# A change to a kernel

A Trainium2 kernel in raw Bass. Each change is traced through the code before it is run; then its result is given, and at the end why.

## The inputs

From the reference program:

~~~python
kernel_name = 'mk_vit_tower_cls_d1_tok_img768_r4_23d01a'
~~~

The reference program's inputs, by name, type and shape:

~~~text
x: float32 [64, 3, 112, 112]
cls_tok: float32 [1, 1, 192]
L0_tok_W: float32 [3840, 192]
L0_tok_b: float32 [192]
L0_tok_gamma: float32 [192]
L0_tok_beta: float32 [192]
L0_attn_Wq: float32 [192, 96]
L0_attn_Wk: float32 [192, 96]
L0_attn_Wv: float32 [192, 192]
L0_attn_Wgk1: float32 [192, 16]
L0_attn_Wgk2: float32 [16, 96]
L0_attn_bgk2: float32 [96]
L0_attn_Wg: float32 [192, 192]
L0_attn_o_norm_w: float32 [16]
L0_attn_Wo: float32 [192, 192]
L0_ffn_f_know: float32 [128, 192, 128]
L0_ffn_r_know: float32 [128, 128, 192]
L0_ffn_W_fk: float32 [192, 64]
L0_ffn_b_fk: float32 [64]
L0_ffn_W_rk: float32 [192, 64]
L0_ffn_b_rk: float32 [64]
L0_ffn_emb_fk: float32 [128, 64]
L0_ffn_emb_rk: float32 [128, 64]
~~~

## The kernel

This version passes the check below. Parts that the changes do not touch are left out, as marked.

~~~python
from contextlib import ExitStack
import numpy as np
import concourse.bass as bass
from concourse import mybir
from concourse.alu_op_type import AluOpType as ALU
ACT = mybir.ActivationFunctionType
F32, BF16 = mybir.dt.float32, mybir.dt.bfloat16
I32, U32, U16 = mybir.dt.int32, mybir.dt.uint32, mybir.dt.uint16
AX = mybir.AxisListType
EXP_LN_SET = 6
B, C, HW, PATCH = 64, 3, 112, 16
GRID = HW // PATCH
NPATCH = GRID * GRID
T = NPATCH + 1
D, KD, H = 192, 96, 12
HK, HV = KD // H, D // H
LR = 16
DH = D // 2
PAIRS = B // 2
ROWS = 2 * T
PROWS = 2 * NPATCH
WIN = PATCH + 2
HALF = WIN // 2
KC = C * WIN
XW = HW + 2
EPS = 1e-5
GATE_DIV = 16.0
CLAMP = 43.0 * GATE_DIV
NTOK = B * T
NTILE = NTOK // 128
NN, R, DS, TOPK = 128, 128, 64, 4
GQ = 4
MAXT = (NTOK * TOPK + NN * 127) // 128
NG = -(-MAXT // GQ)
NG += NG % 2
SLOTS = NG * GQ * 128
SH = ((1, 1), (2, 2), (2, 0), (0, 2), (0, 0))
def vit_kernel(nc, x, cls_tok, tok_W, tok_b, tok_gamma, tok_beta, Wq, Wk, Wv, Wgk1, Wgk2, bgk2, Wg,
               o_norm_w, Wo, f_know, r_know, W_fk, b_fk, W_rk, b_rk, emb_fk, emb_rk, out):
    h1_d = nc.dram_tensor("h1_d", [NTOK, D], F32, kind="Internal").ap()
    xs_d = nc.dram_tensor("xs_d", [SLOTS, D], F32, kind="Internal").ap()
    hp_d = nc.dram_tensor("hp_d", [SLOTS, R], F32, kind="Internal").ap()
    hs_d = nc.dram_tensor("hs_d", [SLOTS, R], F32, kind="Internal").ap()
    op_d = nc.dram_tensor("op_d", [SLOTS, D], F32, kind="Internal").ap()
    out_d = out.rearrange("b t d -> (b t) d")
    with ExitStack() as top:
        def sbt(name, shape, dt=F32):
            return top.enter_context(nc.sbuf_tensor(name, shape, dt))
        know = sbt("know", [128, NN * 2 * R])
        ident = sbt("ident", [128, 128])
        mhalf = sbt("mhalf", [128, 32])
        psum = [top.enter_context(nc.psum_tensor(f"bank{i}", [128, 512], F32)) for i in range(8)]
        sems = {}
        def S(name):
            if name not in sems:
                sems[name] = top.enter_context(nc.semaphore(name))
            return sems[name]
        def hold(eng, name, value, who):
            eng.wait_ge(S(name), value)
            eng.sem_inc(S(f"passed_{who}"), 1)
        K = dict(nc=nc, S=S, hold=hold, know=know, ident=ident, mhalf=mhalf, psum=psum, h1_d=h1_d, xs_d=xs_d,
                 hp_d=hp_d, hs_d=hs_d, op_d=op_d, out_d=out_d)
        part1(K, x, cls_tok, tok_W, tok_b, tok_gamma, tok_beta, Wq, Wk, Wv, Wgk1, Wgk2, bgk2, Wg, o_norm_w, Wo,
              f_know)
        part2(K, f_know, r_know, W_fk, b_fk, W_rk, b_rk, emb_fk, emb_rk)
NCHUNK = (PAIRS - 2) // 2
KCH = 5
NMASK = 9
TAIL = NCHUNK * KCH
def part1(K, x, cls_tok, tok_W, tok_b, tok_gamma, tok_beta, Wq, Wk, Wv, Wgk1, Wgk2, bgk2, Wg, o_norm_w, Wo,
          f_know):
    nc, know, ident, mhalf, psum = (K[k] for k in ("nc", "know", "ident", "mhalf", "psum"))
    h1_d, xs_d, hs_d = K["h1_d"], K["xs_d"], K["hs_d"]
    with ExitStack() as ctx:
        def sb(name, shape, dt=F32):
            return ctx.enter_context(nc.sbuf_tensor(name, shape, dt))
        S, hold = K["S"], K["hold"]
        tail0 = TAIL * 2 * R
        h_res = know[:, tail0:tail0 + PAIRS * D].rearrange("p (i d) -> p i d", d=D)
        gate = know[0:DH, tail0 + PAIRS * D:tail0 + PAIRS * (D + 2 * ROWS)].rearrange("p (i k c) -> p i k c", k=2, c=ROWS)
        stage = know[:, 0:5 * HALF * D].rearrange("p (s v e) -> p s v e", s=5, v=HALF)
        zeros = sb("zeros", [128, 512])
        weff = sb("weff", [2 * KC, HALF, D])
        raw = sb("raw", [KC, 2, GRID, XW])
        img = sb("img", [2 * KC, 2, 2, GRID, HW])
        wq = sb("wq", [DH, 2, KD]); wk = sb("wk", [DH, 2, KD])
        wgk = sb("wgk", [DH, 2, KD]); wgk1T = sb("wgk1T", [LR, 2, DH])
        wgk1 = sb("wgk1", [DH, 2, LR]); wgk2 = sb("wgk2", [LR, KD])
        wv = sb("wv", [DH, 2, D]); wg = sb("wg", [DH, 2, D]); wo = sb("wo", [DH, 2, D])
        onw = sb("onw", [DH, 1]); bgk = sb("bgk", [KD, 1])
        tokb = sb("tokb", [128, D]); gam = sb("gam", [128, D]); bet = sb("bet", [128, D])
        causal = sb("causal", [128, T])
        headm = sb("headm", [KD, H])
        carry = sb("carry", [KD, 2, T])
        s0 = sb("s0", [128, D]); st6 = sb("st6", [128, 2, 6]); mv = sb("mv", [128, 2, 2])
        rs0 = sb("rs0", [128, 1]); rs1 = sb("rs1", [128, 1]); ve = sb("ve", [128, 2])
        xn0 = sb("xn0", [128, D]); xg = sb("xg", [128, D]); xn = sb("xn", [ROWS, D])
        hnT = sb("hnT", [DH, 2, 2, 64])
        zz = sb("zz", [KD, ROWS]); mz = sb("mz", [KD, ROWS]); az = sb("az", [KD, ROWS]); ez = sb("ez", [KD, ROWS])
        lz = sb("lz", [KD, ROWS]); gl = sb("gl", [KD, 2, T]); gs = sb("gs", [KD, 2, T])
        dd = sb("dd", [KD, 2, T]); dc = sb("dc", [KD, 2, T]); eq = sb("eq", [KD, ROWS]); ek = sb("ek", [KD, ROWS])
        qt = sb("qt", [KD, 2, T]); kt = sb("kt", [KD, 2, 2, 64]); qx = sb("qx", [KD, 2, 2, H, T])
        vv = sb("vv", [128, 2, H, 2, HV]); att = sb("att", [128, 2, H, T])
        sq = sb("sq", [T, H * 2 * HV]); ms = sb("ms", [T, H * 2]); mse = sb("mse", [T, H * 2]); rso = sb("rso", [T, H * 2])
        on = sb("on", [T, 2, D]); eg = sb("eg", [DH, 2 * ROWS]); eg1 = sb("eg1", [DH, 2 * ROWS])
        sg = sb("sg", [DH, 2 * ROWS]); oT = sb("oT", [DH, 2, 2, ROWS])
        ps_tok, ps_T, ps_qkg, ps_vg, ps_sa, ps_sb, ps_o, ps_wo = psum
        block = ctx.enter_context(nc.Block())
        N, DEPTH = PAIRS, 4
        T0 = 6
        def ticks(eng, body):
            for t in range(T0):
                body(t, t % 2, lambda d, t=t: 0 <= t - d < N, t)
            with eng.Fori(0, (N - T0) // 2) as j:
                for u in range(2):
                    body(T0 + u + 2 * j, u, lambda d: True, T0)
            for t in range(N, N + DEPTH):
                body(t, t % 2, lambda d, t=t: 0 <= t - d < N, t)
        @block.sync
        def _(eng):
            eng.wait_ge(S("cleared"), 1)
            n = 0
            for s, (u0, v0) in enumerate(SH):
                for c in range(C):
                    wsrc = tok_W[(s * C + c) * PATCH * PATCH:(s * C + c + 1) * PATCH * PATCH, :].rearrange(
                        "(i j) e -> i j e", j=PATCH)
                    nlo = HALF - v0
                    p = c * WIN + u0
                    eng.dma_start(stage[p:p + PATCH, s, v0:HALF, :], wsrc[:, 0:nlo, :]).then_inc(S("w_in"), 16)
                    eng.dma_start(stage[KC + p:KC + p + PATCH, s, 0:PATCH - nlo, :],
                                  wsrc[:, nlo:PATCH, :]).then_inc(S("w_in"), 16)
                    n += 2
            assert n == 30
            xr = x.rearrange("b c (y u) w -> c u b y w", u=PATCH)
            def load_pair(i, u, first):
                if not first or i:
                    hold(eng, "img", i * 32, "sp")
                for b in range(2):
                    src = xr[:, :, bass.ds(i * 2 + b, 1), :, :]
                    for c in range(C):
                        p = c * WIN
                        eng.dma_start(raw[p + 1:p + 17, b, :, 1:1 + HW], src[c, :, 0]).then_inc(S("rows"), 16)
                    eng.dma_start(raw[0:KC:WIN, b, 1:GRID, 1:1 + HW],
                                  src[:, PATCH - 1, 0, 0:GRID - 1, :]).then_inc(S("rows"), 16)
                    eng.dma_start(raw[WIN - 1:KC:WIN, b, 0:GRID - 1, 1:1 + HW],
                                  src[:, 0, 0, 1:GRID, :]).then_inc(S("rows"), 16)
                hold(eng, "rows", i * 160 + 160, "sp")
                if not first:
                    hold(eng, "tok", i - 1, "sp")
                for half in range(2):
                    n = HW if half == 0 else XW - HALF
                    eng.dma_start(img[half * KC:(half + 1) * KC, u, :, :, 0:n],
                                  raw[:, :, :, half * HALF:half * HALF + n]).then_inc(S("img"), 16)
            eng.wait_ge(S("img_clear"), 2)
            load_pair(0, 0, True)
            load_pair(1, 1, True)
            eng.wait_ge(S("weff_done"), 1)
            eng.wait_ge(S("cst"), 9)
            pads = []
            for dst in (xs_d, hs_d):
                flat = dst.rearrange("(p r) d -> p (r d)", p=128)
                total = flat.shape[1]
                pads.append((flat, total, total // NCHUNK // 8 * 8))
            def clear(flat, at, n, m):
                eng.dma_start(flat[:, bass.ds(at, n * m)].rearrange("p (n m) -> p n m", n=n),
                              zeros[:, 0:m].unsqueeze(1).to_broadcast([128, n, m])).then_inc(S("zeroed"), 16)
            with eng.Fori(0, NCHUNK) as j:
                for u in range(2):
                    load_pair(2 * j + 2 + u, u, False)
                for half in range(2):
                    eng.dma_start(know[0:DH, bass.ds(j * (KCH * 2 * R), KCH * 2 * R)].rearrange(
                                      "p (n k r) -> p n k r", k=2, r=R)[:, :, half, :],
                                  f_know[bass.ds(j * KCH, KCH), half * DH:(half + 1) * DH, :].rearrange("n p r -> p n r")
                                  ).then_inc(S("know_in"), 16)
                for flat, total, per in pads:
                    clear(flat, j * per, 8, per // 8)
            for flat, total, per in pads:
                clear(flat, NCHUNK * per, 1, total - NCHUNK * per)
            eng.wait_ge(S("h1"), N)
            h1v = h1_d.rearrange("(i b t) d -> b t i d", b=2, t=T)
            for b in range(2):
                eng.dma_start(h1v[b, 1:T], h_res[b * NPATCH:(b + 1) * NPATCH, :, :]).then_inc(S("h1_out"), 16)
                eng.dma_start(h1v[b, 0:1], h_res[PROWS + b:PROWS + b + 1, :, :]).then_inc(S("h1_out"), 16)
            eng.wait_ge(S("h1_out"), 64)
            eng.wait_ge(S("know_in"), 32 * NCHUNK)
            eng.wait_ge(S("zeroed"), 32 * NCHUNK + 32)
        @block.gpsimd
        def _(eng):
            eng.memset(know[:, 0:5 * HALF * D], 0.0).then_inc(S("cleared"), 1)
            eng.memset(raw[:, :, :, :], 0.0).then_inc(S("img_clear"), 1)
            eng.memset(img[:, :, :, :, :], 0.0).then_inc(S("img_clear"), 1)
            eng.memset(zeros[:, :], 0.0).then_inc(S("cst"), 1)
            eng.memset(mhalf[:, :], -0.5).then_inc(S("cst"), 1)
            eng.memset(ident[:, :], 0.0).then_inc(S("cst"), 1)
            eng.memset(causal[:, :], 0.0).then_inc(S("cst"), 1)
            eng.memset(headm[:, :], 1.0).then_inc(S("cst"), 1)
            eng.memset(carry[:, :, :], 1.0).then_inc(S("cst"), 1)
            eng.memset(kt[:, :, :, :], 0.0).then_inc(S("cst"), 1)
            eng.memset(vv[:, :, :, :, :], 0.0).then_inc(S("cst"), 1)
            eng.memset(hnT[:, :, :, :], 0.0).then_inc(S("cst"), 1)
            eng.wait_ge(S("cst"), 9)
            done = 0
            def masked(tile, keep, fill, base, step, channel):
                nonlocal done
                if done:
                    eng.wait_ge(S("masks"), done)
                eng.affine_select(out=tile, in_=tile, compare_op=keep, fill=fill, base=base,
                                  pattern=[[step, tile.shape[1]]], channel_multiplier=channel).then_inc(S("masks"), 1)
                done += 1
            masked(ident[:, :], ALU.not_equal, 1.0, 0, -1, 1)
            masked(headm[:, :], ALU.is_ge, 0.0, 0, -HK, 1)
            masked(headm[:, :], ALU.is_ge, 0.0, HK - 1, HK, -1)
            for b in range(2):
                half = causal[64 * b:64 * b + 64, :]
                masked(half[:, 0:NPATCH], ALU.is_gt, 1.0, 0, -1, 1)
                masked(half, ALU.not_equal, 1.0, -NPATCH, 0, 1)
            eng.wait_ge(S("masks"), done)
            eng.memset(carry[:, :, 0:1], 0.0).then_inc(S("masks"), 1)
            eng.memset(carry[:, :, NPATCH:T], 0.0).then_inc(S("masks"), 1)
            eng.wait_ge(S("masks"), NMASK)
            def power(dst, src, n, name):
                eng.tensor_tensor(dst, src, mhalf[0:src.shape[0], 0:n], ALU.pow).then_inc(S(name), 1)
            def tick(t, u, has, first):
                if has(4):
                    eng.wait_ge(S("mse"), t - 4 + 1)
                    power(rso[:, :], mse[:, :], 2 * H, "rso")
                if has(0):
                    eng.wait_ge(S("ve0"), t + 1)
                    power(rs0[0:PROWS, :], ve[0:PROWS, 0:1], 1, "rs0")
                    eng.wait_ge(S("ve1"), t + 1)
                    power(rs1[0:ROWS, :], ve[0:ROWS, 1:2], 1, "rs1")
                if has(1):
                    i = t - 1
                    eng.wait_ge(S("qt"), i + 1)
                    if first >= 3:
                        eng.wait_ge(S("scores"), i - 1)
                    for b in range(2):
                        eng.tensor_tensor(qx[:, 1 - u, b, :, :], qt[:, b, :].unsqueeze(1).to_broadcast([KD, H, T]),
                                          headm[:, :].unsqueeze(2).to_broadcast([KD, H, T]),
                                          ALU.mult).then_inc(S("qx"), 1)
            ticks(eng, tick)
        @block.scalar
        def _(eng):
            eng.add_instruction(mybir.InstLoadActFuncSet(name=nc.get_next_instruction_name(),
                                                         act_func_set_id=EXP_LN_SET, ins=[], outs=[]))
            rowv = lambda v: v.rearrange("(o n) -> o n", o=1)
            for dst, src in ((tokb, tok_b), (gam, tok_gamma), (bet, tok_beta)):
                eng.dma_start(dst[:, :], rowv(src).to_broadcast([128, D])).then_inc(S("ld"), 16)
            eng.dma_start(h_res[PROWS:ROWS, :, :],
                          cls_tok.rearrange("a b d -> a (b d)").unsqueeze(1).to_broadcast([2, PAIRS, D])).then_inc(S("ld"), 16)
            for dst, src in ((wq, Wq), (wk, Wk), (wv, Wv), (wg, Wg), (wo, Wo), (wgk1, Wgk1)):
                eng.dma_start(dst[:, :, :], src.rearrange("(k p) n -> p k n", p=DH)).then_inc(S("ld"), 16)
            eng.dma_start(wgk2[:, :], Wgk2).then_inc(S("ld"), 16)
            eng.dma_start(bgk[:, :], bgk2.rearrange("(p o) -> p o", o=1)).then_inc(S("ld"), 16)
            for h in range(KD // HV):
                eng.dma_start(onw[h * HV:(h + 1) * HV, :], o_norm_w.rearrange("(p o) -> p o", o=1)).then_inc(S("ld"), 16)
            def tick(t, u, has, first):
                if has(1):
                    i = t - 1
                    eng.wait_ge(S("T1"), i + 1)
                    if first >= 2:
                        eng.wait_ge(S("proj"), i)
                    src = ps_T[0:DH, 0:2 * ROWS].rearrange("p (k c) -> p k c", k=2)
                    eng.activation(hnT[:, :, :, 0:NPATCH], src[:, :, 0:PROWS].rearrange("p k (b t) -> p k b t", b=2),
                                   ACT.Copy).then_inc(S("hnT"), 1)
                    eng.activation(hnT[:, :, :, NPATCH], src[:, :, PROWS:ROWS], ACT.Copy).then_inc(S("hnT"), 1)
                if has(1):
                    i = t - 1
# ... lines 269 to 297 left out
                if has(1):
                    i = t - 1
                    eng.wait_ge(S("dc"), i + 1)
                    if first >= 2:
                        eng.wait_ge(S("qt"), i)
                        eng.wait_ge(S("kt"), i)
                    flat = dc[:, :, :].rearrange("p b t -> p (b t)")
                    eng.activation(ek[:, :], flat, ACT.Exp, scale=-1.0 / GATE_DIV).then_inc(S("ek"), 1)
                    eng.activation(eq[:, :], flat, ACT.Exp, scale=1.0 / GATE_DIV).then_inc(S("eq"), 1)
            ticks(eng, tick)
        @block.vector
        def _(eng):
            eng.wait_ge(S("w_in"), 480)
            for n in range(4):
                a = stage[0:2 * KC, 0] if n == 0 else weff[:, :, :]
                if n:
                    eng.wait_ge(S("wsum"), n)
                eng.tensor_tensor(weff[:, :, :], a, stage[0:2 * KC, n + 1], ALU.add).then_inc(S("wsum"), 1)
            eng.wait_ge(S("wsum"), 4)
            eng.wait_ge(S("ld"), 16 * 18)
# ... lines 318 to 322 left out
            eng.tensor_copy(wgk[:, :, :], ps_T[0:DH, 0:2 * KD].rearrange("p (k c) -> p k c", k=2)).then_inc(S("wgk"), 1)
            def norm_stats(src, rows, l, i):
                eng.bn_stats(st6[0:rows, l, :], src).then_inc(S(f"st{l}"), 1)
                hold(eng, f"st{l}", i + 1, "dve")
                eng.bn_aggr(mv[0:rows, l, :], st6[0:rows, l, :]).then_inc(S(f"mv{l}"), 1)
                eng.wait_ge(S(f"mv{l}"), i + 1)
                eng.tensor_scalar(ve[0:rows, l:l + 1], mv[0:rows, l, 1:2], EPS, None, ALU.add).then_inc(S(f"ve{l}"), 1)
            def tick(t, u, has, first):
                if has(0):
# ... lines 332 to 385 left out
                if has(4):
                    i = t - 4
                    eng.wait_ge(S("T2"), i + 1)
                    if first >= 6:
                        eng.wait_ge(S("wo"), i - 1)
                    src = ps_T[0:DH, 256:256 + 2 * ROWS].rearrange("p (k b t) -> p k b t", k=2, b=2)
                    gv = gate[:, bass.ds(i, 1), :, :].rearrange("p o k (b t) -> p (o k) b t", b=2)
                    dst = oT[:, u, :, :]
                    eng.tensor_tensor(dst[:, :, 0:PROWS].rearrange("p k (b t) -> p k b t", b=2), src[:, :, :, 0:NPATCH],
                                      gv[:, :, :, 0:NPATCH], ALU.mult).then_inc(S("oT"), 1)
                    eng.tensor_tensor(dst[:, :, PROWS:ROWS], src[:, :, :, NPATCH], gv[:, :, :, NPATCH],
                                      ALU.mult).then_inc(S("oT"), 1)
                if has(3):
# ... lines 399 to 423 left out
                if has(1):
                    i = t - 1
                    eng.wait_ge(S("sg"), i + 1)
                    eng.wait_ge(S("vv"), 2 * i + 2)
                    eng.tensor_tensor(gate[:, bass.ds(i, 1), :, :].rearrange("p o k c -> p (o k) c"), ps_vg[0:DH, D:D + 2 * ROWS].rearrange("p (k c) -> p k c", k=2),
                                      sg[:, :].rearrange("p (k c) -> p k c", k=2), ALU.mult).then_inc(S("gate"), 1)
                if has(2):
                    i = t - 2
                    if first >= 4:
                        eng.wait_ge(S("pv"), i - 1)
                    eng.wait_ge(S("scores"), i + 1)
                    for n, bank in enumerate((ps_sa, ps_sb)):
                        eng.tensor_tensor(att[:, u, 6 * n:6 * n + 6, :],
                                          bank[:, 0:300].rearrange("p (h t) -> p h t", h=6),
                                          causal[:, :].unsqueeze(1).to_broadcast([128, 6, T]),
                                          ALU.mult).then_inc(S("att"), 1)
                if has(4):
                    i = t - 4
                    eng.wait_ge(S("wo"), i + 1)
                    eng.tensor_tensor(h_res[0:ROWS, i, :], h_res[0:ROWS, i, :], ps_wo[0:ROWS, 0:D],
                                      ALU.add).then_inc(S("h1"), 1)
            ticks(eng, tick)
        @block.tensor
        def _(eng):
            eng.wait_ge(S("weff_done"), 1)
            for k in range(2):
                last = eng.transpose(ps_T[0:LR, k * DH:(k + 1) * DH], wgk1[:, k, :], ident[0:DH, 0:DH])
            last.then_inc(S("w1T"), 1)
            eng.wait_ge(S("w1Tc"), 1)
            for k in range(2):
                last = eng.matmul(ps_T[0:DH, k * KD:(k + 1) * KD], wgk1T[:, k, :], wgk2[:, :], start=True, stop=True)
            last.then_inc(S("wgkps"), 1)
            eng.wait_ge(S("wgk"), 1)
            eng.wait_ge(S("img_clear"), 2)
            def tick(t, u, has, first):
                if has(1):
                    i = t - 1
                    eng.wait_ge(S("xn"), i + 1)
                    if first >= 2:
                        eng.wait_ge(S("hnT"), 2 * i)
                    for k in range(2):
                        last = eng.transpose(ps_T[0:DH, k * ROWS:(k + 1) * ROWS], xn[:, k * DH:(k + 1) * DH],
                                             ident[0:ROWS, 0:ROWS])
                    last.then_inc(S("T1"), 1)
                if has(0):
                    i = t
                    eng.wait_ge(S("img"), 32 * i + 32)
                    if first >= 1:
                        eng.wait_ge(S("s0"), i)
                    for v in range(HALF):
                        lhs = img[:, u, :, :, :].rearrange("p b y w -> p (b y w)")[:, v:v + PATCH * (PROWS - 1) + 1:PATCH]
                        last = eng.matmul(ps_tok[0:PROWS, 0:D], lhs, weff[:, v, :], start=(v == 0), stop=(v == HALF - 1))
                    last.then_inc(S("tok"), 1)
                if has(1):
                    i = t - 1
                    eng.wait_ge(S("hnT"), 2 * i + 2)
                    if first >= 2:
                        eng.wait_ge(S("qt"), i)
                        eng.wait_ge(S("kt"), i)
                    for slot, w in ((2, wgk), (1, wk), (0, wq)):
                        for k in range(2):
                            last = eng.matmul(ps_qkg[0:KD, slot * ROWS:(slot + 1) * ROWS], w[:, k, :], hnT[:, k, :, 0:T],
                                              start=(k == 0), stop=(k == 1))
                    last.then_inc(S("gkps"), 1)
                    if first >= 2:
                        eng.wait_ge(S("gate"), i)
                        eng.wait_ge(S("vv"), 2 * i)
                    for m in range(2):
                        for k in range(2):
                            eng.matmul(ps_vg[0:DH, D + m * ROWS:D + (m + 1) * ROWS], wg[:, k, m * DH:(m + 1) * DH],
                                       hnT[:, k, :, 0:T], start=(k == 0), stop=(k == 1))
                    for k in range(2):
                        last = eng.matmul(ps_vg[:, 0:D], hnT[:, k, :, :], wv[:, k, :], start=(k == 0), stop=(k == 1))
                    last.then_inc(S("proj"), 1)
                if has(3):
                    i = t - 3
                    eng.wait_ge(S("att"), 2 * i + 2)
                    eng.wait_ge(S("vv"), 2 * i + 2)
                    if first >= 4:
                        eng.wait_ge(S("on"), i)
                    for h in range(H):
                        last = eng.matmul(ps_o[0:T, h * 2 * HV:(h + 1) * 2 * HV], att[:, 1 - u, h, :],
                                          vv[:, 1 - u, h, :, :], start=True, stop=True)
                    last.then_inc(S("pv"), 1)
                if has(4):
                    i = t - 4
                    hold(eng, "on", i + 1, "pe")
                    if first >= 5:
                        hold(eng, "oT", 2 * i, "pe")
                    for b in range(2):
                        for k in range(2):
                            c = 256 + k * ROWS + b * T
                            last = eng.transpose(ps_T[0:DH, c:c + T], on[:, b, k * DH:(k + 1) * DH], ident[0:T, 0:T])
                    last.then_inc(S("T2"), 1)
                if has(2):
# ... lines 519 to 523 left out
                    for b in range(2):
                        for n, bank in enumerate((ps_sa, ps_sb)):
                            last = eng.matmul(bank[64 * b:64 * b + 64, 0:300], kt[:, u, b, :],
                                              qx[:, u, b, 6 * n:6 * n + 6, :], start=True, stop=True)
                    last.then_inc(S("scores"), 1)
                if has(4):
# ... lines 530 to 537 left out
def part2(K, f_know, r_know, W_fk, b_fk, W_rk, b_rk, emb_fk, emb_rk):
    nc, S, hold, know, ident, mhalf, psum = (K[k] for k in ("nc", "S", "hold", "know", "ident", "mhalf", "psum"))
    h1_d, out_d = K["h1_d"], K["out_d"]
    sorted_in = (K["xs_d"], K["hs_d"])
    sorted_out = (K["hp_d"], K["op_d"])
    width_in, width_out = (D, R), (R, D)
    NT4 = NG * GQ
    HT = NT4 // 2
    IDX, EXPS, ZS, REC = 0, 8, 16, 18
    with ExitStack() as ctx:
        def sb(name, shape, dt=F32):
            return ctx.enter_context(nc.sbuf_tensor(name, shape, dt))
# ... lines 550 to 558 left out
        before = sb("before", [128, 128], BF16)
# ... lines 560 to 578 left out
        def ticks(eng, body, depth, n=N, t0=T0):
            for t in range(t0):
                body(t, t % 2, lambda d, t=t: 0 <= t - d < n, t)
            with eng.Fori(0, (n - t0) // 2) as j:
                for u in range(2):
                    body(t0 + u + 2 * j, (t0 + u) % 2, lambda d: True, t0)
            for t in range(n, n + depth):
                body(t, t % 2, lambda d, t=t: 0 <= t - d < n, t)
# ... lines 587 to 591 left out
        xT = free1[:, 0:2 * GQ * 256].rearrange("p (u c) -> p u c", u=2)
        at = 2 * GQ * 256
        acc = free1[:, at:at + TOPK * D].rearrange("p (j d) -> p j d", d=D)
        at += TOPK * D
        resid = free1[:, at:at + 2 * D].rearrange("p (u d) -> p u d", d=D)
        def xg_of(r, u):
            return xg[:, u, :, :].rearrange("p q d -> p (q d)")[:, 0:GQ * width_in[r]].rearrange(
                "p (q d) -> p q d", q=GQ)
        def eo_of(r, u):
            return eo[:, u, :, :].rearrange("p q d -> p (q d)")[:, 0:GQ * width_out[r]].rearrange(
                "p (q d) -> p q d", q=GQ)
        @block.sync
        def _(eng):
            eng.dma_start(h1c[:, :, :], h1_d.rearrange("(n p) d -> p n d", p=128)).then_inc(S("h1c"), 16)
            for half in range(2):
                eng.dma_start(know[0:DH, TAIL * 2 * R:].rearrange("p (n k r) -> p n k r", k=2, r=R)[:, :, half, :],
                              f_know[TAIL:NN, half * DH:(half + 1) * DH, :].rearrange("n p r -> p n r")
                              ).then_inc(S("know2"), 16)
            def group_rows(dram, g):
                return dram[bass.ds(g * (GQ * 128), GQ * 128), :].rearrange("(q p) d -> p q d", p=128)
            for r in range(2):
                for u in range(2):
                    eng.wait_ge(S(f"scat{r}{u}"), 64 * ((N + 1 - u) // 2))
                def tick(t, u, has, first, r=r):
                    if has(0):
                        if first >= 2:
                            hold(eng, f"xTp{r}", t - 1, "sp")
                        eng.dma_start(xg_of(r, u), group_rows(sorted_in[r], t)).then_inc(S(f"rows_in{r}{u}"), 16)
                    if has(2):
                        g = t - 2
                        hold(eng, f"eoA{r}", g + 1, "sp")
                        hold(eng, f"eoV{r}", g + 1, "sp")
                        eng.dma_start(group_rows(sorted_out[r], g), eo_of(r, u)).then_inc(S(f"rows_out{r}{u}"), 16)
                ticks(eng, tick, 2, NG, G0)
                if r == 0:
                    eng.wait_ge(S("prod0"), NG)
                    for c in range(4):
                        n0 = c * (NN // 4)
                        eng.dma_start(know[:, n0 * D:(n0 + NN // 4) * D].rearrange("p (n d) -> p n d", d=D),
                                      r_know[n0:n0 + NN // 4].rearrange("n r d -> r n d")).then_inc(S("rknow"), 16)
            def tick(t, u, has, first):
                if has(0):
                    if first >= 2:
                        hold(eng, "y", t - 1, "sp")
                    eng.dma_start(resid[:, u, :], h1_d[bass.ds(t * 128, 128), :]).then_inc(S(f"resid{u}"), 16)
                if has(1):
                    i = t - 1
                    hold(eng, "y", i + 1, "sp")
                    eng.dma_start(out_d[bass.ds(i * 128, 128), :], rows_out[:, 1 - u, :]).then_inc(S(f"out{1 - u}"), 16)
            ticks(eng, tick, 1)
            for u in range(2):
                eng.wait_ge(S(f"out{u}"), 16 * ((N + 1 - u) // 2))
        @block.gpsimd
        def _(eng):
            eng.memset(emb[:, :, :], 0.0).then_inc(S("emb0"), 1)
            eng.memset(phalf[:, :], 0.5).then_inc(S("cst2"), 1)
            eng.memset(onesf[:, :], 1.0).then_inc(S("cst2"), 1)
            eng.memset(before[:, :], 1.0).then_inc(S("cst2"), 1)
            eng.memset(upto[:, :], 1.0).then_inc(S("cst2"), 1)
            eng.iota(colI[:, :], pattern=[[1, NN]], base=0, channel_multiplier=0).then_inc(S("cst2"), 1)
            eng.iota(rowI[:, :], pattern=[[HT, 2]], base=0, channel_multiplier=1).then_inc(S("cst2"), 1)
            eng.wait_ge(S("cst2"), 6)
            eng.affine_select(out=before[:, :], in_=before[:, :], compare_op=ALU.is_gt, fill=0.0, base=0,
                              pattern=[[1, 128]], channel_multiplier=-1).then_inc(S("cst2"), 1)
            eng.wait_ge(S("cst2"), 7)
            eng.affine_select(out=upto[:, :], in_=upto[:, :], compare_op=ALU.is_ge, fill=0.0, base=0,
                              pattern=[[-1, 128]], channel_multiplier=1).then_inc(S("cst2"), 1)
            eng.wait_ge(S("cst2"), 8)
            eng.wait_ge(S("ess"), 2)
            eng.tensor_tensor(enr[:, :], ess[:, :], phalf[:, :], ALU.pow).then_inc(S("enr"), 1)
            def tick(t, u, has, first):
                if has(0):
                    eng.wait_ge(S("veb"), t + 1)
                    eng.tensor_tensor(rs[:, :], ve[:, :], mhalf[:, 0:1], ALU.pow).then_inc(S("rsb"), 1)
            ticks(eng, tick, 2)
            eng.wait_ge(S("ordered"), 1)
            def scatter(r, u, n_pos, n_rows, row_sem, dram, width):
                hold(eng, f"pos{r}", n_pos, "pool")
                hold(eng, row_sem, n_rows, "pool")
                for j in range(TOPK):
                    eng.indirect_dma_start(
                        out=dram, out_offset=bass.IndirectOffsetOnAxis(ap=posI[:, r, u, j:j + 1], axis=0),
                        in_=rows_out[:, u, 0:width], in_offset=None).then_inc(S(f"scat{r}{u}"), 16)
            def gather(u, dram, width, sem):
                for j in range(TOPK):
                    eng.indirect_dma_start(
                        out=got[:, u, j, 0:width], out_offset=None, in_=dram,
                        in_offset=bass.IndirectOffsetOnAxis(ap=gposI[:, u, j:j + 1], axis=0)).then_inc(S(f"{sem}{u}"), 16)
            def tick(t, u, has, first):
                if has(0):
                    scatter(0, u, t + 1, t + 1, "staged", sorted_in[0], D)
            ticks(eng, tick, 0)
            for u in range(2):
                eng.wait_ge(S(f"rows_out0{u}"), 16 * (NG // 2))
            def tick(t, u, has, first):
                if has(0):
                    hold(eng, "gpos", t + 1, "pool")
                    if first >= 2:
                        hold(eng, "mix", 4 * (t - 1), "pool")
                    gather(u, sorted_out[0], R, "gath")
                if has(1):
                    scatter(1, 1 - u, t, 4 * t, "mix", sorted_in[1], R)
            ticks(eng, tick, 1)
            for u in range(2):
                eng.wait_ge(S(f"rows_out1{u}"), 16 * (NG // 2))
            def tick(t, u, has, first):
                if has(0):
                    hold(eng, "gpos", N + t + 1, "pool")
                    if first >= 2:
                        hold(eng, "y", t - 1, "pool")
                    gather(u, sorted_out[1], D, "gathy")
            ticks(eng, tick, 0)
        @block.scalar
        def _(eng):
# ... lines 706 to 720 left out
            def tick(t, u, has, first):
# ... lines 722 to 739 left out
                if has(1):
# ... lines 741 to 744 left out
                    for r in range(2):
                        if r or first >= 2:
                            eng.wait_ge(S("esum"), 2 * i + r)
                        eng.activation(junk[:, :], lg[:, r, :], ACT.Exp, bias=negm[:, r:r + 1],
# ... lines 749 to 758 left out
            def tick(t, u, has, first):
                if has(0):
                    if first >= 2:
                        eng.wait_ge(S(f"scat0{u}"), 64 * (t // 2) if isinstance(t, int) else (t - u) * 32)
                    eng.activation(rows_out[:, u, :], hn2[:, t, :], ACT.Copy).then_inc(S("staged"), 1)
            ticks(eng, tick, 0)
            for r in range(2):
                def tick(t, u, has, first, r=r):
                    if has(0):
                        eng.wait_ge(S(f"xTp{r}"), t + 1)
                        if first >= 2:
                            eng.wait_ge(S(f"prod{r}"), t - 1)
                        eng.activation(xT[0:DH if r == 0 else 128, u, 0:512 if r == 0 else 256],
                                       psum[0][0:DH if r == 0 else 128, 0:512 if r == 0 else 256],
                                       ACT.Copy).then_inc(S(f"xTA{r}"), 1)
                    if has(1):
                        g = t - 1
                        eng.wait_ge(S(f"prod{r}"), g + 1)
                        if first >= 3:
                            eng.wait_ge(S(f"rows_out{r}{1 - u}"), (g // 2) * 16 if isinstance(g, int) else (g - 1 + u) * 8)
                        eng.activation(eo_of(r, 1 - u)[:, 0:2, :],
                                       psum[2 + 2 * (1 - u)][:, 0:2 * width_out[r]].rearrange("p (q d) -> p q d", q=2),
# ... lines 781 to 783 left out
        def _(eng):
# ... lines 785 to 880 left out
            def positions(r, i, u, i_done):
                eng.wait_ge(S("ro"), N * r + i_done) if i_done is not None or r else None
                eng.tensor_tensor(ro[:, :], rank[:, i, r * NN:(r + 1) * NN], off[:, r, :], ALU.add).then_inc(S("ro"), 1)
                eng.wait_ge(S("ro"), N * r + i + 1)
                for j in range(TOPK):
                    eng.scalar_tensor_tensor(out=pjs[:, j, :], in0=col[:, :],
                                             scalar=recs[:, i, IDX + 4 * r + j:IDX + 4 * r + j + 1], in1=ro[:, :],
                                             op0=ALU.is_equal, op1=ALU.mult,
                                             accum_out=posf[:, j:j + 1]).then_inc(S("pj"), 1)
                eng.wait_ge(S("pj"), 4 * (N * r + i + 1))
                eng.tensor_copy(posI[:, r, u, :], posf[:, :]).then_inc(S(f"pos{r}"), 1)
                eng.tensor_copy(pos_all[:, i, r, :], posf[:, :]).then_inc(S("pall"), 1)
            def tick(t, u, has, first):
                if has(0):
                    if first >= 2:
                        eng.wait_ge(S(f"scat0{u}"), 64 * (t // 2) if isinstance(t, int) else (t - u) * 32)
                    positions(0, t, u, t if first >= 1 else None)
            ticks(eng, tick, 0)
            def expert(r):
                def tick(t, u, has, first):
                    if has(0):
# ... lines 902 to 904 left out
                        if r == 0:
                            eng.tensor_copy(xT[0:DH, u, 512:1024], psum[1][0:DH, :]).then_inc(S("xTV0"), 1)
                        else:
                            eng.tensor_copy(xT[:, u, 256:512], psum[1][:, 0:256]).then_inc(S("xTV1"), 1)
                    if has(1):
                        g = t - 1
                        eng.wait_ge(S(f"prod{r}"), g + 1)
                        if first >= 3:
                            eng.wait_ge(S(f"rows_out{r}{1 - u}"), (g // 2) * 16 if isinstance(g, int) else (g - 1 + u) * 8)
                        eng.tensor_copy(eo_of(r, 1 - u)[:, 2:4, :],
                                        psum[3 + 2 * (1 - u)][:, 0:2 * width_out[r]].rearrange("p (q d) -> p q d", q=2)
# ... lines 916 to 921 left out
            def tick(t, u, has, first):
                if has(0):
                    if first >= 2:
                        eng.wait_ge(S(f"gath{u}"), 64 * (t // 2) if isinstance(t, int) else (t - u) * 32)
                    eng.tensor_copy(gposI[:, u, :], pos_all[:, t, 0, :]).then_inc(S("gpos"), 1)
                    if first >= 2:
                        eng.wait_ge(S(f"scat1{u}"), 64 * (t // 2) if isinstance(t, int) else (t - u) * 32)
                    positions(1, t, u, t)
                if has(1):
                    i, v = t - 1, 1 - u
                    eng.wait_ge(S(f"gath{v}"), 64 * (i // 2) + 64 if isinstance(i, int) else (i - v) * 32 + 64)
                    for j in range(TOPK):
                        w = wts[:, i, 0, j:j + 1]
                        if j == 0:
                            eng.tensor_scalar(acc[:, 0, 0:R], got[:, v, 0, 0:R], w, None, ALU.mult).then_inc(S("mix"), 1)
                        else:
                            eng.wait_ge(S("mix"), 4 * i + j)
                            dst = rows_out[:, v, 0:R] if j == TOPK - 1 else acc[:, j, 0:R]
                            eng.scalar_tensor_tensor(out=dst, in0=got[:, v, j, 0:R], scalar=w, in1=acc[:, j - 1, 0:R],
                                                     op0=ALU.mult, op1=ALU.add).then_inc(S("mix"), 1)
            ticks(eng, tick, 1)
# ... lines 943 to 946 left out
            def tick(t, u, has, first):
                if has(0):
                    if first >= 2:
                        eng.wait_ge(S(f"gathy{u}"), 64 * (t // 2) if isinstance(t, int) else (t - u) * 32)
                    eng.tensor_copy(gposI[:, u, :], pos_all[:, t, 1, :]).then_inc(S("gpos"), 1)
                if has(1):
                    i, v = t - 1, 1 - u
                    eng.wait_ge(S(f"gathy{v}"), 64 * (i // 2) + 64 if isinstance(i, int) else (i - v) * 32 + 64)
                    if first >= 3:
                        eng.wait_ge(S(f"out{v}"), 16 * (i // 2) if isinstance(i, int) else (i - v) * 8)
                    eng.wait_ge(S(f"resid{v}"), 16 * (i // 2) + 16 if isinstance(i, int) else (i - v) * 8 + 16)
                    for j in range(TOPK):
                        if j or first >= 2:
                            eng.wait_ge(S("ymix"), 4 * i + j)
                        dst = rows_out[:, v, :] if j == TOPK - 1 else acc[:, j, :]
                        src = resid[:, v, :] if j == 0 else acc[:, j - 1, :]
                        ins = eng.scalar_tensor_tensor(out=dst, in0=got[:, v, j, :], scalar=wts[:, i, 1, j:j + 1],
                                                       in1=src, op0=ALU.mult, op1=ALU.add)
                        ins.then_inc(S("ymix"), 1)
                    eng.wait_ge(S("ymix"), 4 * i + 4)
# ... lines 967 to 969 left out
        def _(eng):
# ... lines 971 to 976 left out
            def tick(t, u, has, first):
                if has(2):
                    i = t - 2
                    eng.wait_ge(S("oh"), 8 * i + 8)
                    for j in range(TOPK):
                        last = eng.matmul(psum[0][:, 0:2 * NN], before[:, :], oh[:, j, :, :],
                                          start=(first == 2 and j == 0), stop=False, skip_group_check=True)
                    last.then_inc(S("rankp"), 1)
                    eng.wait_ge(S("rank"), i + 1)
# ... lines 986 to 989 left out
                if has(1):
                    i = t - 1
                    eng.wait_ge(S("qT"), i + 1)
                    if first >= 2:
                        eng.wait_ge(S("lg"), i)
                    eng.matmul(psum[1][:, 0:2 * NN], qT[:, :], embT[:, :, :], start=True, stop=True).then_inc(S("lgp"), 1)
                if has(0):
                    hold(eng, "xn2", t + 1, "pe")
# ... lines 998 to 1055 left out
_INS = ["x", "cls_tok", "L0_tok_W", "L0_tok_b", "L0_tok_gamma", "L0_tok_beta", "L0_attn_Wq", "L0_attn_Wk",
# ... lines 1057 to 1059 left out
_OUTS = [((B, T, D), "float32")]
def kernel(**inputs):
# ... lines 1062 to 1067 left out
    for name in _INS:
        a = _np.ascontiguousarray(inputs[name])
        arrays[f"in_{name}_dram"] = a
        args.append(nc.dram_tensor(f"in_{name}_dram", a.shape, _mybir.dt.from_np(a.dtype), kind="ExternalInput").ap())
    for i, (shape, dtype) in enumerate(_OUTS):
        dt = _mybir.dt.from_np(_np.dtype(dtype))
        args.append(nc.dram_tensor(f"out_{i}_dram", shape, dt, kind="ExternalOutput").ap())
# ... lines 1075 to 1079 left out
~~~

## The check

Each version is built for the chip and then run in the instruction-level simulator with its race detector on. The run must end, and the outputs must be finite and agree with the reference within bounds. A version can fail by a data race, a semaphore race, a deadlock, NaN or inf, wrong values, a read of memory that it has not written, or a refusal by the build. The simulator fills memory that was never written with NaN and refuses most reads of bytes that still belong to an earlier tile.

## Change 1, to the kernel above

~~~diff
--- before.py
+++ after.py
@@ -81,7 +81,7 @@
         stage = know[:, 0:5 * HALF * D].rearrange("p (s v e) -> p s v e", s=5, v=HALF)
         zeros = sb("zeros", [128, 512])
         weff = sb("weff", [2 * KC, HALF, D])
-        raw = sb("raw", [KC, 2, GRID, XW])
+        raw = sb("raw", [KC, 2, 2, GRID, XW])
         img = sb("img", [2 * KC, 2, 2, GRID, HW])
         wq = sb("wq", [DH, 2, KD]); wk = sb("wk", [DH, 2, KD])
         wgk = sb("wgk", [DH, 2, KD]); wgk1T = sb("wgk1T", [LR, 2, DH])
@@ -132,50 +132,61 @@
                     n += 2
             assert n == 30
             xr = x.rearrange("b c (y u) w -> c u b y w", u=PATCH)
-            def load_pair(i, u, first):
-                if not first or i:
-                    hold(eng, "img", i * 32, "sp")
+            def load_rows(i, u):
                 for b in range(2):
                     src = xr[:, :, bass.ds(i * 2 + b, 1), :, :]
                     for c in range(C):
                         p = c * WIN
-                        eng.dma_start(raw[p + 1:p + 17, b, :, 1:1 + HW], src[c, :, 0]).then_inc(S("rows"), 16)
-                    eng.dma_start(raw[0:KC:WIN, b, 1:GRID, 1:1 + HW],
-                                  src[:, PATCH - 1, 0, 0:GRID - 1, :]).then_inc(S("rows"), 16)
-                    eng.dma_start(raw[WIN - 1:KC:WIN, b, 0:GRID - 1, 1:1 + HW],
-                                  src[:, 0, 0, 1:GRID, :]).then_inc(S("rows"), 16)
-                hold(eng, "rows", i * 160 + 160, "sp")
+                        eng.dma_start(raw[p + 1:p + 17, u, b, :, 1:1 + HW], src[c, :, 0]).then_inc(S(f"rows{u}"), 16)
+                    eng.dma_start(raw[0:KC:WIN, u, b, 1:GRID, 1:1 + HW],
+                                  src[:, PATCH - 1, 0, 0:GRID - 1, :]).then_inc(S(f"rows{u}"), 16)
+                    eng.dma_start(raw[WIN - 1:KC:WIN, u, b, 0:GRID - 1, 1:1 + HW],
+                                  src[:, 0, 0, 1:GRID, :]).then_inc(S(f"rows{u}"), 16)
+            def spread(i, u, first):
+                hold(eng, f"rows{u}", 160 + (i // 2 * 160 if isinstance(i, int) else (i - u) * 80), "sp")
                 if not first:
                     hold(eng, "tok", i - 1, "sp")
                 for half in range(2):
                     n = HW if half == 0 else XW - HALF
                     eng.dma_start(img[half * KC:(half + 1) * KC, u, :, :, 0:n],
-                                  raw[:, :, :, half * HALF:half * HALF + n]).then_inc(S("img"), 16)
+                                  raw[:, u, :, :, half * HALF:half * HALF + n]).then_inc(S("img"), 16)
             eng.wait_ge(S("img_clear"), 2)
-            load_pair(0, 0, True)
-            load_pair(1, 1, True)
+            load_rows(0, 0)
+            load_rows(1, 1)
+            spread(0, 0, True)
+            spread(1, 1, True)
+            eng.wait_ge(S("img"), 32)
+            load_rows(2, 0)
             eng.wait_ge(S("weff_done"), 1)
             eng.wait_ge(S("cst"), 9)
-            pads = []
-            for dst in (xs_d, hs_d):
+            def clear(dst, j, n=8):
                 flat = dst.rearrange("(p r) d -> p (r d)", p=128)
                 total = flat.shape[1]
-                pads.append((flat, total, total // NCHUNK // 8 * 8))
-            def clear(flat, at, n, m):
-                eng.dma_start(flat[:, bass.ds(at, n * m)].rearrange("p (n m) -> p n m", n=n),
+                per = total // NCHUNK // 8 * 8
+                m = per // n if n > 1 else total - NCHUNK * per
+                eng.dma_start(flat[:, bass.ds(j * per, n * m)].rearrange("p (n m) -> p n m", n=n),
                               zeros[:, 0:m].unsqueeze(1).to_broadcast([128, n, m])).then_inc(S("zeroed"), 16)
-            with eng.Fori(0, NCHUNK) as j:
+            def chunk(j, last):
                 for u in range(2):
-                    load_pair(2 * j + 2 + u, u, False)
-                for half in range(2):
-                    eng.dma_start(know[0:DH, bass.ds(j * (KCH * 2 * R), KCH * 2 * R)].rearrange(
-                                      "p (n k r) -> p n k r", k=2, r=R)[:, :, half, :],
-                                  f_know[bass.ds(j * KCH, KCH), half * DH:(half + 1) * DH, :].rearrange("n p r -> p n r")
-                                  ).then_inc(S("know_in"), 16)
-                for flat, total, per in pads:
-                    clear(flat, j * per, 8, per // 8)
-            for flat, total, per in pads:
-                clear(flat, NCHUNK * per, 1, total - NCHUNK * per)
+                    i = 2 * j + 2 + u
+                    if u == 0 or not last:
+                        hold(eng, "img", i * 32, "sp")
+                        load_rows(i + 1, 1 - u)
+                    spread(i, u, False)
+                    if u == 0:
+                        for half in range(2):
+                            eng.dma_start(know[0:DH, bass.ds(j * (KCH * 2 * R), KCH * 2 * R)].rearrange(
+                                              "p (n k r) -> p n k r", k=2, r=R)[:, :, half, :],
+                                          f_know[bass.ds(j * KCH, KCH), half * DH:(half + 1) * DH, :].rearrange("n p r -> p n r")
+                                          ).then_inc(S("know_in"), 16)
+                        clear(hs_d, j)
+                    else:
+                        clear(xs_d, j)
+            with eng.Fori(0, NCHUNK - 1) as j:
+                chunk(j, False)
+            chunk(NCHUNK - 1, True)
+            for dst in (xs_d, hs_d):
+                clear(dst, NCHUNK, 1)
             eng.wait_ge(S("h1"), N)
             h1v = h1_d.rearrange("(i b t) d -> b t i d", b=2, t=T)
             for b in range(2):
@@ -187,7 +198,7 @@
         @block.gpsimd
         def _(eng):
             eng.memset(know[:, 0:5 * HALF * D], 0.0).then_inc(S("cleared"), 1)
-            eng.memset(raw[:, :, :, :], 0.0).then_inc(S("img_clear"), 1)
+            eng.memset(raw[:, :, :, :, :], 0.0).then_inc(S("img_clear"), 1)
             eng.memset(img[:, :, :, :, :], 0.0).then_inc(S("img_clear"), 1)
             eng.memset(zeros[:, :], 0.0).then_inc(S("cst"), 1)
             eng.memset(mhalf[:, :], -0.5).then_inc(S("cst"), 1)
~~~

### Trace

1. The diff, hunk by hunk.
   - `raw` becomes `[KC, 2, 2, GRID, XW]`, so it has a slot per parity.
   - `load_pair` splits into `load_rows(i, u)`, which writes `raw[.., u, ..]` and raises `rows{u}`, and `spread(i, u, first)`, which reads `raw[:, u]`, writes `img[.., u, ..]` and raises `img`. The `img` hold leaves the function.
   - The prologue is now rows 0, rows 1, spread 0, spread 1, wait `img` 32, rows 2.
   - `clear` takes the destination and a chunk number. It writes `xs_d`/`hs_d` and raises `zeroed`.
   - `chunk(j, last)` replaces the loop body. The Fori has NCHUNK - 1 trips, and the last chunk is written out.
   - The `raw` memset gains an index.

2. Space. One `raw` was 2\*7\*114\*4 = 6384 bytes and is now 12768. The limit is near, so the bytes are added up.
   - know 131072, ident and mhalf 640, zeros 2048, weff 6912, raw 12768, img 12544: 165984.
   - wq, wk, wgk 2304; wgk1T, wgk1, wgk2 1280; wv, wg, wo 4608; onw, bgk 8; tokb, gam, bet 2304; causal, headm, carry 648: 177136.
   - s0 768, stats 80, xn0/xg/xn 2304, hnT 1024, zz to lz 2000, gl/gs/dd/dc 1600, eq/ek 800, qt 400, kt 1024: 187136.
   - qx 9600, vv 3072, att 4800, sq 1536, ms/mse/rso 288, on 1536, eg/eg1/sg 2400, oT 1600: 211968.
   
   The Trainium skill's SBUF page gives about 208 KiB usable, 212992 bytes. Rounding each tensor to 32 bytes would add 416, giving 212384. It fits with little to spare.

3. Row counts. `load_rows` issues 2\*(3+2) = 10 DMAs, 160 on one parity.
   - Pair 0 waits `rows0` 160 and pair 1 waits `rows1` 160.
   - Pair 2 (j=0) waits 160 + 2\*80 = 320 on `rows0`. Pair 3 waits 160 + (3-1)\*80 = 320 on `rows1`.
   - Pair 16 waits 160 + 16\*80 = 1440, which is nine loads.
   - Pair 31 waits 160 + 15\*160 = 2560, which is sixteen loads.
   
   Could a later load on one parity feed an earlier wait? In the loop rows i+2 are issued after spread(i), whose hold on `rows{u}` has already passed, so each of these waits is met only by the full set.

4. Coverage of loads. The prologue loads rows 0, 1 and 2. Chunk j loads 2j+3 and 2j+4. Chunk 13 loads 29 and 30. The last chunk (j=14) loads 31 with u=0 and none with u=1. Every pair 0 to 31 is loaded once. The source index never reaches pair 32.

5. Reuse of `raw` in the loop. Chunk 0, u=0: i=2, `hold(eng, "img", 64)`, then rows 3 go into slot 1, last read by spread 1. With `img` at 64 all four DMAs of spreads 0 and 1 are complete. u=1: i=3, hold 96, then rows 4 go into slot 0, read by spread 2. At j=7, i=16 holds 512, so spreads 0 to 15 are complete. The reuse inside the loop is ordered.

6. Reuse of `img`. Spread(i) waits `tok` i-1, meaning the matmuls of pairs 0 to i-2 are complete. Slot u was last read by pair i-2. This closes for 2, 16 and 31.

7. Clears. `xs_d`: total 232\*192 = 44544, per 2968, m 371, remainder 24. `hs_d`: total 29696, per 1976, m 247, remainder 56. Every m is below 512. `zeroed` is 16\*(30+2) = 512, and the wait asks 32\*15+32 = 512. `know_in` is 32\*15, as asked. The `know` writes still come after `weff_done`, so `stage` is no longer read.

8. Removed waits. The old `load_pair(1, 1, True)` began with `hold(eng, "img", 32)`, so both DMAs of pair 0 finished before the spread of pair 1 was issued. The new text is:
   `spread(0, 0, True)` / `spread(1, 1, True)` / `eng.wait_ge(S("img"), 32)` / `load_rows(2, 0)`.
   Is there any `img` wait between the two spreads? Spread(1) begins with `hold(rows1, 160)` only, and rows 1 were issued before spread 0, so that hold says nothing about spread 0. With `first` true there is no `tok` hold. Four DMAs, 16 each on `img`, are in flight together, 64 in all.

9. What can meet `wait_ge(S("img"), 32)`? The two increments of pair 0 can, but so can one of pair 0 and one of pair 1, both of pair 1, or a mixture of partial engine counts. The DMA page of the Trainium skill says completion is not FIFO per issuing engine, and that two DMAs in flight sharing a semaphore can let an earlier threshold pass before the earlier one has landed. The sync queue's issue order therefore does not close this.

10. Consequences of the early pass. `load_rows(2, 0)` writes `raw[:, 0]` while spread 0 may still be reading it. On the tensor queue, pair 0 waits `img` 32\*0+32 = 32 and reads `img[:, 0]` with a half possibly not landed. That second wait comes later, behind `weff_done`, but no ordering of spread 0 follows from `weff_done`.

11. The last chunk. j=14: i=30 holds 960, loads 31 and issues spread(30). Then u=1 with `last` skips the hold, and spread(31) is issued after `rows1` 2560 and `tok` 30. `tok` 30 means pairs 0 to 29 are done, which does not imply `img` 992. The PE's wait for pair 30, `img` 992, can be met by increments of spread 31. The same defect appears here a second time.

12. Other checks. The `raw` indexing leaves three or four dimensions in each DMA, matching its source. The memset covers both slots and is waited for through `img_clear` 2, so padding rows and columns are zero in slot 1 too. No wait lacks enough increments: `img` ends at 1024 and the PE's last wait is 1024, so no deadlock shows.

13. Weighing. Certain from the program text: `img` >= 32 has four unordered increments able to meet it. This holds on every schedule as a matter of ordering and is met early, at the sync engine's own wait. The data race on `raw` and `img` follows from it, so it ranks second. Wrong values would need an actual bad completion order. A space refusal remains a small risk at a few hundred bytes of margin. The forecast is a semaphore race on `img`.

Verdict before the run: it fails with a semaphore race (chance of passing: 7 in 100).

### Result

The version failed with a semaphore race.

~~~text
SemaphoreRace: SP (I-113) waits for semaphore $106 img >= 32, which can be met by SP (I-106) (incremented it to 16), SP (I-107) (incremented it to 32) and also by SP (I-110) (incremented it to 48), SP (I-111) (incremented it to 64): on hardware the wait may pass after either.
~~~

## Trying a fix

Steps 8 and 9 found this fault: I-106 and I-107 belong to `spread(0, 0, True)`, I-110 and I-111 to `spread(1, 1, True)`, and I-113 waits too late. The `img` 32 wait must separate them. Step 11's skipped 992 hold needs the same cure.

~~~diff
--- before.py
+++ after.py
@@ -155,6 +155,6 @@
             load_rows(1, 1)
             spread(0, 0, True)
+            eng.wait_ge(S("img"), 32)
             spread(1, 1, True)
-            eng.wait_ge(S("img"), 32)
             load_rows(2, 0)
             eng.wait_ge(S("weff_done"), 1)
@@ -170,6 +170,6 @@
                 for u in range(2):
                     i = 2 * j + 2 + u
+                    hold(eng, "img", i * 32, "sp")
                     if u == 0 or not last:
-                        hold(eng, "img", i * 32, "sp")
                         load_rows(i + 1, 1 - u)
                     spread(i, u, False)
~~~

Every spread is now issued after all `img` increments of the earlier pairs: 32 before pair 1, 64 to 960 before pairs 2 to 30, and 992 before pair 31. `load_rows(2, 0)` still follows the 32 wait, and rows are still loaded ahead into the other slot. No increment, tile or semaphore is added, and no wait depends on later work. A fault hidden behind the first stop, in the new row counts or clears, is the remaining risk and looks small. Chance of passing: 91 in 100.

The patched version passed the check.

With the patch the reported race is gone, and the check reports none at the last chunk either, where no run had reported one. The patched version was not run on a chip, and neither hunk was tested alone. It keeps the row prefetch but gives up the overlap of spreads 0 and 1, and of 30 and 31. The forecast's "No increment" is false: the last chunk's second `hold` runs `eng.sem_inc(S(f"passed_{who}"), 1)` once more, on `passed_sp`. No printed line waits for it.

## Why change 1 failed

In the passing kernel, `hold(eng, "img", i * 32, "sp")` opened each `load_pair` after the first, so only one pair's spread was in flight.

A run on the chip could go wrong. By the Trainium skill's DMA page, a 54-partition copy uses 9 engines and its issuer posts 7 at once. Four copies give 28 before any data lands, and 4 of 36 engine completions then pass the wait (not run).

The trace in hindsight. The forecast of a semaphore race on `img` was right. Steps 8 and 9 decided it and hold. The space total of 211968 bytes, the 416 bytes of rounding, the row counts and the `zeroed` count of 512 recount correctly.

Step 11's second fault also stands, though the message does not reach it. The patched version lacks it, since spread 31 is issued only after `img` 992. The run settles step 2's doubt, as the build accepted the size. Step 2's 208 KiB limit came from a skill page, not from the builder.

To carry over. When a load loop is split into prefetched stages, list for each DMA semaphore wait every increment that is not ordered after it, including those that another engine issues. An increment that the wait does not count must be ordered after the wait or after the increments that it counts. A wait between the two transfers gives that order, and separate semaphores remove the need for it, at the prologue and at a peeled last trip alike.
